# A change to a kernel

A Trainium2 kernel in raw Bass. Each change is traced through the code before it is run; then its result is given, and at the end why.

## The inputs

The reference program's inputs, by name, type and shape:

~~~text
x: float32 [3125, 128]
src: int32 [53125]
dst: int32 [53125]
edge_attr_32: float32 [53125, 32]
L0_gnn_W: float32 [128, 128]
L0_gnn_att: float32 [256]
L0_gnn_bias: float32 [128]
L1_gnn_Wq: float32 [128, 128]
L1_gnn_bq: float32 [128]
L1_gnn_Wk: float32 [128, 128]
L1_gnn_bk: float32 [128]
L1_gnn_Wv: float32 [128, 128]
L1_gnn_bv: float32 [128]
L1_gnn_We: float32 [32, 8]
L1_gnn_be: float32 [8]
L1_gnn_Wo: float32 [128, 128]
L1_gnn_bo: float32 [128]
L1_gnn_gamma: float32 [128]
L1_gnn_beta: float32 [128]
~~~

## The kernel

This version passes the check below. Parts that the changes do not touch are left out, as marked.

~~~python
from contextlib import ExitStack
import concourse.bass as bass
from concourse import mybir
F32 = mybir.dt.float32
BF16 = mybir.dt.bfloat16
I32 = mybir.dt.int32
ALU = mybir.AluOpType
ACT = mybir.ActivationFunctionType
AX = mybir.AxisListType
NODES, EDGES, F, ED, H = 3125, 53125, 128, 32, 8
DH = F // H
P = 128
BN = 125
BLOCKS = NODES // BN
TILES = -(-EDGES // P)
FULL = EDGES // P
REST = EDGES - FULL * P
GV = P // H
GROUPS = -(-(TILES + BLOCKS - 1) // GV)
VISITS = GROUPS * GV
USED = TILES + BLOCKS - 1
LASTQ = -(-(USED - (GROUPS - 1) * GV) // (P // 32))
QUARTERS = 4 * (GROUPS - 1) + LASTQ
SUMMED = QUARTERS * 4
UNROLL = 3
QV = 4
VP = 112
VK = VISITS // VP
# ... lines 29 to 39 left out
CHUNKS = [(s, min(3, BLOCKS - s)) for s in range(0, BLOCKS, 3)]
PAIRS = -(-BLOCKS // 2)
FOURS = -(-BLOCKS // 4)
# ... lines 43 to 48 left out
def gnn_kernel(nc, x, src, dst, edge_attr, w0, att, bias0, wq, bq, wk, bk, wv, bv, we, be, wo, bo, gamma,
               beta, out):
    ctx = ExitStack()
    def sb(name, shape, dt=F32):
        return ctx.enter_context(nc.sbuf_tensor(name, shape, dt))
    def sem(name):
        return ctx.enter_context(nc.semaphore(name))
    def wait(eng, s, value):
        if not isinstance(value, int) or value > 0:
            if isinstance(s, Signal):
                eng.wait_ge(s.s, s.base + value)
            else:
                eng.wait_ge(s, value)
    with ctx:
# ... lines 63 to 68 stand in the diff
        hn = sb("hn", [BN, BLOCKS, F])
        h0b = sb("h0b", [P, VISITS * H])
        h0 = h0b[0:BN, 0:BLOCKS * W0].rearrange("p (b f) -> p b f", f=W0)
        ebias = h0b[:, 0:VISITS * H].rearrange("p (v h) -> p v h", h=H)
        nd = sb("nd", [BN, BLOCKS, 2 * H])
        nd3 = sb("nd3", [BN, BLOCKS, 3, 2 * H], BF16)
        acc = sb("acc", [BN, BLOCKS, H * SLOT])
        qe = sb("qe", [P, VISITS * H])
        eb_nat = qe[:, 0:VISITS * H]
        q_sb = qe[0:BN, 0:BLOCKS * F].rearrange("p (b f) -> p b f", f=F)
        G = sb("G", [P, UNROLL, GV, W1])
        kv = G[0:BN, :, :, :].rearrange("p u v f -> p (u v f)")[:, 0:BLOCKS * W1].rearrange(
            "p (b f) -> p b f", f=W1)
        work = G[0:BN, :, :, :].rearrange("p u v f -> p (u v f)")[:, 0:BLOCKS * F].rearrange(
            "p (b f) -> p b f", f=F)
        work2 = G[0:BN, :, :, :].rearrange("p u v f -> p (u v f)")[:, BLOCKS * F:2 * BLOCKS * F].rearrange(
            "p (b f) -> p b f", f=F)
        bias_v = G[0:VP, :, :, :].rearrange("p u v f -> p (u v f)")[:, 8192:8192 + VK * P * H].rearrange(
            "p (k e h) -> p k e h", k=VK, h=H)
        rows_i = G[0:VP, :, :, :].rearrange("p u v f -> p (u v f)")[:, 0:VK * ROW].bitcast(I32).rearrange(
            "p (k r) -> p k r", k=VK)
        S = sb("S", [P, UNROLL, GV, BN])
        ST_ = sb("ST", [P, GV, P])
        ST = ST_[0:BN, :, :]
        ST_b = ST_[0:BN, :, :].rearrange("p v e -> p (v e)").bitcast(BF16)[:, 0:GV * P].rearrange("p (v e) -> p v e", v=GV)
        PV = sb("PV", [P, GV, H, SLOT])
        prod = sb("prod", [P, UNROLL, QV * F])
        attr_in = prod
        rows = sb("rows", [P, 2, VISITS])
        chain_pen = rows[0:H, :, :]
        offs = [rows[32 * k + 32:32 * k + 33, 0, :].bitcast(I32) for k in range(3)]
        def views(tensor, start, shapes):
            made, at = [], start
            for parts, shape, dt in shapes:
                size = 1
                for d in shape:
                    size *= d
                v = tensor[0:parts, at:at + size]
                if dt is not F32:
                    v = v.bitcast(dt)
                names = "abc"[:len(shape)]
                made.append(v.rearrange(f"p ({' '.join(names)}) -> p {' '.join(names)}", **dict(zip(names, shape)))
                            if len(shape) > 1 else v)
                at += size
# ... lines 113 to 121 stand in the diff
            (BN, (6, BLOCKS * H), F32), (VP, (VK, ROW), F32)))
        nst = nst_.rearrange("p k (b h) -> p k b h", h=H)
        pen = sb("pen", [P, GROUPS, P + 1], BF16)
        pcur = sb("pcur", [P, UNROLL, P + 1], BF16)
        idx_all = sb("idx_all", [P, VISITS], I32)
        lid = sb("lid", [P, VISITS])
        first_lid = sb("first_lid", [H, GROUPS])
        raw = sb("raw", [P, GV, H])
        sc = sb("sc", [P, GV, H])
        es = sb("es", [P, 2, GV, H])
# ... lines 132 to 135 left out
        D = sb("D", [H, UNROLL, 2, GV + 1])
# ... lines 137 to 147 left out
        attrT = sb("attrT", [P, QV * P])
        ident = sb("ident", [P, P])
        ones = sb("ones", [P, P])
# ... lines 151 to 158 stand in the diff
        Hsel = sb("Hsel", [P, H])
        E0 = sb("E0", [P, H])
        pad_i = sb("pad_i", [1, 2, P + 2], I32)
        FL = sb("FL", [TILES // QV, 2, QV])
        vstat = sb("vstat", [VP, 10, VK])
        tidx = sb("tidx", [VP, VK], I32)
        chain_b = sb("chain_b", [VP, 2, VK, H])
# ... lines 166 to 171 left out
        WeBD = sb("WeBD", [P, QV, H])
        rowv = sb("rowv", [BN, 7, F])
        be_r = sb("be_r", [P, H])
        st = sb("st", [BN, 6, BLOCKS])
        halves = sb("halves", [BN, BLOCKS, 6])
        mv = sb("mv", [BN, BLOCKS, 2])
        eps = sb("eps", [BN, 2])
        bank = [ctx.enter_context(nc.psum_tensor(f"bank{i}", [P, 512], F32)) for i in range(8)]
        tp = bank[0:2]
        ex = bank[2:4]
# ... lines 182 to 188 left out
        s_attr = [sem(f"attr_in{k}") for k in range(UNROLL)]
        s_rows = sem("rows_in")
        s_const = sem("constants")
        s_pool = sem("pool_done")
# ... lines 193 to 198 stand in the diff
        s_idx0 = sem("first_indices")
        s_watt, s_wps, s_wc = sem("att_blocks"), sem("weights_products"), sem("weights_ready")
# ... lines 201 to 207 left out
        LOOP_SEMS = dict(S_ready=QUARTERS, distances=QUARTERS, t_done=QUARTERS, st_ready=QUARTERS, expanded=QUARTERS, qk_done=0,
                         score_parts=GROUPS, scores_ready=GROUPS, es_ready=GROUPS, scoreT=GROUPS, esT_ready=GROUPS,
                         smax_ready=GROUPS, edge_scans=2 * GROUPS, rh_ready=GROUPS, hop1=GROUPS, x_done=GROUPS,
                         carry=GROUPS, u_done=GROUPS, hop2=GROUPS, cc_mul=GROUPS, cc_done=GROUPS, f_done=GROUPS,
                         m_done=GROUPS, dd_ready=2 * GROUPS, p_ready=GROUPS, ps_ready=GROUPS, pT=GROUPS, pcols=GROUPS,
                         pv_ready=QUARTERS, mm_done=SUMMED, acc_added=SUMMED, df=2 * GROUPS, r8_ready=GROUPS,
                         ohf_ready=GROUPS, al_mm=GROUPS, al_ready=GROUPS, rescaled=GROUPS,
                         pcur_ready=GROUPS)
# ... lines 216 to 222 left out
        L = [Layer(0), Layer(1)]
        s_gath = [[sem(f"gathered_{u}_{j}") for j in range(GV // QV)] for u in range(UNROLL)]
        a_T, a_Te, a_mm, a_out = sem("attrT_ps"), sem("attrT"), sem("bias_mm"), sem("bias_sb")
# ... lines 226 to 236 left out
        def run_groups(eng, step, behind=2):
            for g in range(UNROLL + 1):
                step(g, g % UNROLL, g // UNROLL, quarters(g), g > 0, quarters(g - 2))
            rounds = (GROUPS - 1) // UNROLL - 1
            with eng.Fori(1, rounds) as i:
                for k in range(UNROLL):
                    step(UNROLL * i + (1 + k), (1 + k) % UNROLL, i + (1 + k) // UNROLL, 4, True, 4)
            for g in range(UNROLL * rounds + 1, GROUPS + behind):
                step(g, g % UNROLL, g // UNROLL, quarters(g), g <= GROUPS, quarters(g - 2))
        def has_attr(g, new):
            return new > 0 and not (isinstance(g, int) and g >= AG)
        def attr_done(q):
            return min(q + 1, AG) if isinstance(q, int) else q + 1
        @block.sync
        def _(sp):
            x_v = x.rearrange("(b p) f -> p b f", p=BN)
            def load_x(k):
                b0, b1 = CHUNKS[X_PARTS[k][0]][0], sum(CHUNKS[X_PARTS[k][1] - 1])
                sp.dma_start(xs[:, b0:b1, :], x_v[:, b0:b1, :]).then_inc(s_x[k], 16)
            a = 96 * QV * P
            sp.dma_start(dst_nat[0:96, :], dst[0:a].rearrange("(p c) -> p c", p=96)).then_inc(s_dst, 16)
            sp.wait_ge(s_const, 1)
            b = 103 * QV * P
            sp.dma_start(dst_nat[96:103, :], dst[a:b].rearrange("(p c) -> p c", c=QV * P)).then_inc(s_dst, 16)
            sp.dma_start(dst_nat[103:104, 0:EDGES - b], dst[b:EDGES].rearrange("(a c) -> a c", a=1)).then_inc(s_dst, 16)
            for k in range(len(X_PARTS)):
                load_x(k)
            for k, w in enumerate((wq, wk, wv)):
                sp.dma_start(Wqkv[:, F * k:F * k + F], w).then_inc(s_w, 16)
            sp.dma_start(Wo[:, :], wo).then_inc(s_w, 16)
            sp.wait_ge(s_v, 1)
            for c in range(QV):
                sp.dma_start(WeBD[ED * c:ED * c + ED, c, :], we).then_inc(s_w, 16)
            for k, b in enumerate((bias0, bq, bk, bv, bo, gamma, beta)):
                sp.dma_start(rowv[:, k, :], b.rearrange("(a f) -> a f", a=1).to_broadcast([BN, F])).then_inc(s_w, 16)
            sp.dma_start(be_r[:, :], be.rearrange("(a f) -> a f", a=1).to_broadcast([P, H])).then_inc(s_w, 16)
            m = EDGES - 127 * TILES
            sp.dma_start(attr_tail[0:m, :], edge_attr[127 * TILES:EDGES, :]).then_inc(s_tail, 16)
            sp.dma_start(attr_tail[m:AG * ATTR_C, :], ones[0:AG * ATTR_C - m, 0:ED]).then_inc(s_tail, 16)
            sp.wait_ge(s_acc0, 1)
            sp.dma_start(bias_rows[TILES:TILES + 1, :], acc[0:1, :, :].rearrange("p b f -> p (b f)")[:, 0:P * H]).then_inc(s_bz, 16)
            table0_v = table0.rearrange("(b p) f -> p b f", p=BN)
# ... lines 279 to 287 stand in the diff
                to = attr_in[:, u, :]
                for lo, hi in ((0, 112), (112, 127)):
                    sp.dma_start(to[lo:hi, :],
                                 bass.AP(tensor=edge_attr.tensor, offset=lo * TILES * ED + g * (ATTR_C * ED),
                                         ap=[[TILES * ED, hi - lo], [1, ATTR_C * ED]])).then_inc(s_attr[u], 16)
                sp.dma_start(to[127:128, :], bass.AP(tensor=attr_tail.tensor, offset=g * (ATTR_C * ED),
                                                     ap=[[ATTR_C * ED, 1], [1, ATTR_C * ED]])).then_inc(s_attr[u], 16)
            run_groups(sp, step, behind=0)
            sp.wait_ge(a_out, AG)
            sp.dma_start(bias_rows.rearrange("t c -> (t c)")[0:P * TILES * H].rearrange("(p c) -> p c", p=P),
                         eb_nat[:, 0:TILES * H]).then_inc(s_ebout, 16)
            table1_v = table1.rearrange("(b p) f -> p b f", p=BN)
# ... lines 300 to 305 stand in the diff
                sp.dma_start(out_v[:, b0:b0 + nb, :], work[:, b0:b0 + nb, :]).then_inc(s_out, 16)
            sp.wait_ge(s_out, 16 * len(CHUNKS))
            sp.wait_ge(s_tab[0], 16 * len(CHUNKS))
            sp.wait_ge(s_tab[1], 16 * len(CHUNKS))
            sp.wait_ge(s_ebout, 16)
            sp.wait_ge(s_er, 160)
            sp.wait_ge(s_bz, 16)
        @block.gpsimd
        def _(pool):
            n = [0]
            Rep4 = Rep.rearrange("p r (v h) -> p r v h", h=H)
            def then(ins):
                n[0] += 1
                ins.then_inc(s_pool, 1)
                pool.wait_ge(s_pool, n[0])
            then(pool.memset(dst_nat[96:TILES // QV, :], NODES - 1))
# ... lines 322 to 327 left out
            pool.memset(ident[:, :], 0.0).then_inc(s_pool, 1)
# ... lines 329 to 332 left out
            pool.iota(iota_i[:, :], pattern=[[1, P]], base=0, channel_multiplier=0).then_inc(s_pool, 1)
            pool.iota(thr_i[:, :], pattern=[[BN, BLOCKS - 1]], base=BN, channel_multiplier=0).then_inc(s_pool, 1)
            pool.iota(vcol_i[:, :], pattern=[[VP, VK]], base=0, channel_multiplier=1).then_inc(s_pool, 1)
# ... lines 336 to 353 left out
            for k in range(VK):
                pool.indirect_dma_start(rows_i[:, k, :], None, edge_rows,
                                        bass.IndirectOffsetOnAxis(ap=tidx[:, k:k + 1], axis=0)).then_inc(s_rows, 16)
            pool.memset(acc[:, :, :], 0.0).then_inc(s_acc0, 1)
            def gathers(n, table, w):
                s = L[n]
                for g in range(GROUPS):
                    u = g % UNROLL
                    for j in range(quarters(g)):
                        if n == 1 and g == UNROLL - 1 and j == 0:
                            pool.wait_ge(s_ebt, VK * H)
                        wait(pool, s["pv_ready"], 4 * (g - UNROLL) + j + 1)
# ... lines 366 to 375 left out
            wait(pool, L[0]["pv_ready"], 4 * (GROUPS - 1))
            for k in range(VK):
                pool.indirect_dma_start(bias_v[:, k, :, :].rearrange("p e h -> p (e h)"), None, bias_rows,
                                        bass.IndirectOffsetOnAxis(ap=tidx[:, k:k + 1], axis=0)).then_inc(s_ebin, 16)
# ... lines 380 to 382 left out
        def _(act):
# ... lines 384 to 387 left out
            act.dma_start(edge_rows[1:FULL, P:ROW],
                          bass.AP(tensor=dst.tensor, offset=P - 1, ap=[[P, FULL - 1], [1, P + 2]])).then_inc(s_er, 16)
# ... lines 390 to 402 left out
            act.activation(WA[:, 0:F], sm[:, 0:F], ACT.Copy).then_inc(s_wc, 1)
            act.activation(WA[:, F:F + 2 * H], sm[:, F:F + 2 * H], ACT.Copy).then_inc(s_wc, 1)
# ... lines 405 to 414 left out
            def features0(n):
# ... lines 416 to 418 left out
                act.activation(h0[:, b0:b0 + nb, :], got[:, :, 0:W0], ACT.Copy).then_inc(L[0].sem["feat_out"], 1)
                act.activation(nd[:, b0:b0 + nb, 0:H], got[:, :, W0:W0 + H], ACT.Copy).then_inc(L[0].sem["feat_done"], 1)
# ... lines 421 to 428 left out
            act.activation(idx_all[:, 0:VISITS], tp[0][:, 0:VISITS], ACT.Copy).then_inc(s_vte, 1)
            act.activation(lid[:, :], tp[1][:, 0:VISITS], ACT.Copy).then_inc(s_vte, 1)
# ... lines 431 to 433 left out
            for k, w in enumerate((H * SLOT, F, 3 * 2 * H)):
                act.activation(offs[k], ex[0][0:1, 0:VISITS], ACT.Copy, scale=float(w)).then_inc(s_vte, 1)
            act.wait_ge(s_vt, 4)
            for k in range(2):
                to = chain_pen[:, k, :].rearrange("p (g v) -> p g v", v=GV)
                act.activation(to[:, :, ::-1] if k else to, bank[4 + k][0:H, 0:VISITS].rearrange("p (g v) -> p g v", v=GV),
                               ACT.Copy, scale=BIG).then_inc(s_vte, 1)
            act.wait_ge(s_vt, 5)
            act.activation(first_lid[:, :], sm[0:H, 256:256 + GROUPS], ACT.Copy).then_inc(s_vte, 1)
            for c in range(-(-GROUPS // 3)):
                ng = min(3, GROUPS - 3 * c)
                act.wait_ge(s_pent, c + 1)
                wait(act, s_penfree, c - 1)
                act.activation(prod[:, c % 2, 0:ng * (P + 2)], ms[c % 2][:, 0:ng * (P + 2)], ACT.Copy,
                               scale=BIG).then_inc(s_pene, 1)
# ... lines 449 to 459 stand in the diff
                        last = act.activation(S[:, u, v, :], iota_n[:, 0:BN], ACT.Abs,
                                              bias=lid[:, bass.ds(g * GV + v, 1)], scale=-1.0)
                    last.then_inc(s.sem["distances"], 1)
                    wait(act, s["distances"], 4 * g + j + 1)
                    act.activation(S[:, u, QV * j:QV * j + QV, :], S[:, u, QV * j:QV * j + QV, :], ACT.Relu,
                                   bias=ones[:, 0:1], scale=-1.0).then_inc(s.sem["S_ready"], 1)
                def step(g, u, i, new, mid, old):
                    q = g - 1
                    k = 2 - n
                    if new:
                        one_hot(g, u, 0)
                    if mid and n == 0:
                        wait(act, s["scoreT"], q + 1)
# ... lines 473 to 496 stand in the diff
                        act.activation(AL[:, :], sm[0:BN, 128:128 + H], ACT.Exp).then_inc(s.sem["al_ready"], 1)
                    if new:
                        wait(act, s["m_done"], g - UNROLL + 1)
                        if n == 0:
                            wait(act, s["ps_ready"], g - UNROLL + 1)
                        act.activation(pcur[:, u, :], pen_f[:, bass.ds(g * (P + 1), P + 1)], ACT.Copy).then_inc(s.sem["pcur_ready"], 1)
                    if mid:
                        wait(act, s["pT"], q + 1)
                        wait(act, s["mm_done"], GV * q)
                        act.activation(PV[:, :, :, DH:DH + k].rearrange("p v h k -> p (v h) k"),
                                       sT[:, 2 * P:(2 + k) * P].rearrange("p (k c) -> p c k", k=k), ACT.Copy).then_inc(s.sem["pcols"], 1)
                    if n == 0 and has_attr(g, new):
                        wait(act, a_mm, g + 1)
                        act.activation(eb_nat[:, bass.ds(g * (ATTR_C * H), ATTR_C * H)], sm[:, 256:256 + ATTR_C * H],
                                       ACT.Copy).then_inc(a_out, 1)
                run_groups(act, step)
            act.wait_ge(s_penfree, -(-GROUPS // 3))
            layer(0)
            for k in range(len(CHUNKS) + 1):
                if k < len(CHUNKS):
                    spread(L[1], k)
                if k:
                    normalised(L[1], k - 1, hn, xs, ACT.Relu)
                    b0, nb = CHUNKS[k - 1]
                    wait(act, L[1]["hT_ps"], k)
                    act.activation(HT_all[:, b0 * BN:(b0 + nb) * BN], tp[(k - 1) % 2][:, 0:nb * BN], ACT.Copy).then_inc(L[1].sem["hT"], 1)
            for h in range(H):
                act.wait_ge(s_ebt, VK * (h + 1))
                act.activation(ebias[:, :, h], tp[h % 2][:, 0:VISITS], ACT.Identity, bias=be_r[:, h:h + 1]).then_inc(s_ebe, 1)
            act.wait_ge(s_qmm, FOURS)
            layer(1)
            def msgs_transposed(n):
# ... lines 529 to 531 left out
                act.activation(HT[:, n % 2, 0:nb * BN], tp[n % 2][:, 0:nb * BN], ACT.Copy).then_inc(s_fTe, 1)
# ... lines 533 to 540 left out
        def _(pe):
# ... lines 542 to 547 left out
            pe.transpose(sm[:, 0:F], w0n[:, :], ident[:, :]).then_inc(s_wps, 1)
# ... lines 549 to 573 left out
            for k in range(VK):
                last = pe.transpose(tp[0][:, VP * k:VP * k + VP], rows_f[:, k, 0:P], iv)
            last.then_inc(s_vt, 1)
            pe.wait_ge(s_vlid, 1)
            for k in range(VK):
                last = pe.transpose(tp[1][:, VP * k:VP * k + VP], lid_v[:, k, :], iv)
            last.then_inc(s_vt, 1)
            for k in range(VK):
                last = pe.matmul(ex[0][0:1, VP * k:VP * k + VP], vstat[:, 5, k:k + 1], iv, start=True, stop=True)
            last.then_inc(s_vt, 1)
            for m in range(2):
                for k in range(VK):
                    last = pe.matmul(bank[4 + m][0:H, VP * k:VP * k + VP],
# ... lines 587 to 589 left out
            pe.matmul(sm[0:H, 256:256 + GROUPS], E0[:, :], lid[:, 0:VISITS:GV], start=True, stop=True).then_inc(s_vt, 1)
            pe.wait_ge(s_const, 3)
            pe.wait_ge(s_vte, 7)
            for c in range(-(-GROUPS // 3)):
                wait(pe, s_pene, c - 1)
                for g in range(3 * c, min(3 * c + 3, GROUPS)):
                    last = pe.matmul(ms[c % 2][:, (g % 3) * (P + 2):(g % 3 + 1) * (P + 2)],
                                     Rep[:, g % GK, :], rows_f[:, g // GK, P:ROW],
                                     start=True, stop=True)
                last.then_inc(s_pent, 1)
            def layer(n):
# ... lines 601 to 612 stand in the diff
                        wait(pe, s["qk_done"], 4 * g + j - 1)
                    elif j == 0:
                        wait(pe, s["es_ready"], g)
                    for k in range(QV):
                        v = QV * j + k
                        off = pe.snap(regs[v], min_val=0, max_val=(BLOCKS - 1) * width)
# ... lines 619 to 627 stand in the diff
                    if p == 0:
                        wait(pe, s["pcols"], r + 1)
# ... lines 630 to 632 left out
                    for k in range(2):
                        pe.matmul(ms[p % 2][0:BN, k * 256:k * 256 + H * SLOT], S[:, ur, 2 * p + k, :],
                                  PV[:, 2 * p + k, :, :].rearrange("p h k -> p (h k)"),
                                  start=True, stop=True).then_inc(s.sem["mm_done"], 1)
                def step(g, u, i, new, mid, old):
                    q = g - 1
                    if mid:
# ... lines 640 to 642 left out
                        if n == 0:
                            wait(pe, s["es_ready"], q + 1)
                            wait(pe, s["esT_ready"], q)
                            pe.transpose(sT[:, P:2 * P], es[:, 1, :, :].rearrange("p v h -> p (v h)"), ident[:, :])
# ... lines 647 to 653 stand in the diff
                        wait(pe, s["rh_ready"], q + 1)
                        wait(pe, s["x_done"], q)
                        wait(pe, s["u_done"], q)
                        wait(pe, s["al_ready"], q)
                        if n == 0:
                            wait(pe, a_out, attr_done(q))
                        pe.matmul(sm[0:H, 0:2 * GV], Hsel[:, :], RH[:, :, :].rearrange("p k v -> p (k v)"),
                                  start=True, stop=True).then_inc(s.sem["hop1"], 1)
# ... lines 662 to 668 stand in the diff
                        wait(pe, s["carry"], q + 1)
                        wait(pe, s["cc_mul"], q)
                        d = D[:, (u + 2) % UNROLL, :, :]
                        for k in range(2):
                            last = pe.matmul(sm[:, 64 + GV * k:64 + GV * k + GV], HselT[:, :, :].rearrange("p v h -> p (v h)"),
                                             d[:, k, k:k + GV], start=True, stop=True)
                        last.then_inc(s.sem["hop2"], 1)
# ... lines 676 to 689 stand in the diff
                        expand(g, 2)
                    if 2 * old > 5:
                        sums(g, u, 5)
                    if new > 3:
                        expand(g, 3)
                    if 2 * old > 6:
                        sums(g, u, 6)
                    if n == 0 and has_attr(g, new):
# ... lines 698 to 704 stand in the diff
                        if n == 0:
                            wait(pe, s["ps_ready"], q + 1)
                            pe.transpose(sT[:, 3 * P:4 * P], PS[:, :], ident[:, :])
                        pe.transpose(sT[:, 2 * P:3 * P], EP[:, 0, :], ident[:, :]).then_inc(s.sem["pT"], 1)
# ... lines 709 to 711 left out
                    if 2 * old > 7:
                        sums(g, u, 7)
                    if n == 0 and has_attr(g, new):
                        wait(pe, a_Te, g + 1)
                        wait(pe, a_out, g)
                        wait(pe, s["al_ready"], g)
                        for k in range(QV):
                            last = pe.matmul(sm[:, 256 + 32 * k:256 + 32 * k + 32], attrT[:, k * P:k * P + P],
                                             WeBD[:, :, :].rearrange("p c h -> p (c h)"), start=True, stop=True)
                        last.then_inc(a_mm, 1)
                run_groups(pe, step)
# ... lines 723 to 746 left out
            pe.wait_ge(s_ebin, 16 * VK)
            for h in range(H):
                wait(pe, s_ebe, h - 1)
                for k in range(VK):
                    pe.transpose(tp[h % 2][:, VP * k:VP * k + VP], bias_v[:, k, :, h], ident[0:VP, 0:VP]).then_inc(s_ebt, 1)
# ... lines 752 to 762 left out
            for n, (b0, nb) in enumerate(CHUNKS):
                pe.wait_ge(s_fin_on, n + 1)
                wait(pe, s_fTe, n - 1)
                for k in range(nb):
                    last = pe.transpose(tp[n % 2][:, k * BN:k * BN + BN], work2[:, b0 + k, :], ident[0:BN, 0:BN])
# ... lines 768 to 772 left out
        def _(ve):
            n_v = [0]
            def then(ins):
                n_v[0] += 1
                ins.then_inc(s_v, 1)
                ve.wait_ge(s_v, n_v[0])
            regs = [ve.alloc_register(f"ve_off{k}") for k in range(GV)]
            ve.memset(WeBD[:, :, :], 0.0).then_inc(s_v, 1)
            ve.memset(D[:, :, :, :], LOW).then_inc(s_v, 1)
            n_v[0] += 2
            ve.memset(eps[:, :], 1e-5).then_inc(s_eps, 1)
            nb_ = BLOCKS - 1
            t4 = TILES // QV
# ... lines 786 to 792 stand in the diff
                                  FL[:, :, :].unsqueeze(2).to_broadcast([t4, 2, nb_, QV]),
                                  thr_row[0:t4, :].unsqueeze(1).unsqueeze(3).to_broadcast([t4, 2, nb_, QV]), ALU.is_lt))
            ve.tensor_reduce(below.rearrange("p w b -> p (w b)"), before_, AX.X, ALU.add).then_inc(s_fl, 1)
            ve.tensor_scalar(vstat[:, 0, :], vcol[:, :], FAR, None, op0=ALU.subtract).then_inc(s_v, 1)
            ve.memset(cuts[:, 6, :], 0.0).then_inc(s_v, 1)
            ve.tensor_copy(iota_n[:, :], iota_i[:, :]).then_inc(s_v, 1)
            n_v[0] += 3
            ve.wait_ge(s_v, n_v[0])
            first_in, last_in, inside, rank, visit, tile = (cuts[:, k, :] for k in range(6))
            ve.wait_ge(s_cuts, 1)
            then(ve.tensor_copy(cuts[:, 0:2, :].rearrange("p w b -> p (w b)"), bank[2][0:VP, 0:2 * nb_]))
            then(ve.tensor_tensor(inside, first_in, last_in, ALU.subtract))
            then(ve.tensor_tensor_scan(rank, cuts[:, 6, :], inside, 0.0, ALU.add, ALU.add))
            then(ve.scalar_tensor_tensor(tile, inside, -FAR, last_in, op0=ALU.mult, op1=ALU.add))
            then(ve.tensor_tensor(visit, tile, rank, ALU.add))
            def visits_by_cut(to, limit, cut, op):
                then(ve.tensor_tensor(cmpb[:, VK * to:VK * to + VK, :], cut.unsqueeze(1).to_broadcast([VP, VK, nb_]),
                                      limit.unsqueeze(2).to_broadcast([VP, VK, nb_]), op))
            visits_by_cut(0, vstat[:, 0, :], visit, ALU.is_le)
            then(ve.tensor_reduce(vstat[:, 1, :], cmpb[:, 0:VK, :], AX.X, ALU.add))
            then(ve.tensor_tensor(vstat[:, 2, :], vcol[:, :], vstat[:, 1, :], ALU.subtract))
# ... lines 814 to 816 left out
            for k in range(2):
                ve.tensor_scalar(attblk[:, k * H:k * H + H], headmask[:, :], attc[:, k:k + 1], None, op0=ALU.mult).then_inc(s_v, 1)
            n_v[0] += 2
            ve.wait_ge(s_v, n_v[0])
# ... lines 821 to 841 left out
            def transposed0(n):
# ... lines 843 to 845 left out
                ve.tensor_copy(HT[:, n % 2, 0:nb * BN], tp[n % 2][:, 0:nb * BN]).then_inc(L[0].sem["hT"], 1)
            def visit_blocks():
# ... lines 848 to 851 left out
                ve.tensor_reduce(vstat[:, 5, :], cmpb[:, VK:2 * VK, :], AX.X, ALU.add).then_inc(s_v, 1)
                n_v[0] += 1
                then(ve.tensor_reduce(vstat[:, 6, :], cmpb[:, 2 * VK:3 * VK, :], AX.X, ALU.add))
                then(ve.tensor_tensor(vstat[:, 1, :], vstat[:, 1, :], vstat[:, 5, :], ALU.add))
                then(ve.tensor_tensor(vstat[:, 1, :], vstat[:, 1, :], vstat[:, 6, :], ALU.subtract))
                then(ve.tensor_scalar(vstat[:, 5, :], vstat[:, 1, :], float(BLOCKS - 1), None, op0=ALU.min))
                then(ve.tensor_scalar(vstat[:, 6, :], vstat[:, 5, :], float(BN), None, op0=ALU.mult))
            def visit_rows():
                ve.wait_ge(s_rows, 16 * VK)
                ve.tensor_copy(rows_f[:, :, :], rows_i[:, :, :]).then_inc(s_rowsf, 1)
                ve.wait_ge(s_rowsf, 1)
                ve.tensor_tensor(vstat[:, 7, :], rows_f[:, :, P], rows_f[:, :, 2 * P], ALU.subtract).then_inc(s_v, 1)
                ve.tensor_tensor(vstat[:, 8, :], rows_f[:, :, P + 1], rows_f[:, :, 2 * P + 1], ALU.subtract).then_inc(s_v, 1)
                n_v[0] += 2
                then(ve.tensor_tensor(lid_v[:, :, :], rows_f[:, :, P + 1:2 * P + 1],
                                      vstat[:, 6, :].unsqueeze(2).to_broadcast([VP, VK, P]), ALU.subtract))
# ... lines 868 to 873 stand in the diff
                        if k == c0:
                            ve.wait_ge(s_x[part], 16)
# ... lines 876 to 890 left out
            ve.scalar_tensor_tensor(nd[:, :, H:2 * H], nst[:, 0, :, :], SLOPE, nst[:, 0, :, :], op0=ALU.mult,
                                    op1=ALU.max).then_inc(s_v, 1)
            n_v[0] += 1
            ve.wait_ge(s_v, n_v[0])
# ... lines 895 to 900 left out
            ve.tensor_reduce(Hsel[:, :], ident[:, :].rearrange("p (v h) -> p h v", h=H), AX.X, ALU.add).then_inc(s_v, 1)
            ve.tensor_scalar(Wqkv[:, 0:F], Wqkv[:, 0:F], DH ** -0.5, None, op0=ALU.mult).then_inc(s_v, 1)
            n_v[0] += 2
            then(ve.tensor_scalar(rowv[:, 1, :], rowv[:, 1, :], DH ** -0.5, None, op0=ALU.mult))
            for c in range(-(-GROUPS // 3)):
                ng = min(3, GROUPS - 3 * c)
# ... lines 907 to 909 left out
            ve.wait_ge(s_penfree, -(-GROUPS // 3))
            ve.wait_ge(s_vte, 8)
            ve.wait_ge(s_bz, 16)
            def layer(n):
# ... lines 914 to 916 left out
                def step(g, u, i, new, mid, old):
                    q, r = g - 1, g - 2
                    uq, ur = (u + 2) % UNROLL, (u + 1) % UNROLL
# ... lines 920 to 923 left out
                    off = []
                    def load_offsets(k):
                        if old:
# ... lines 927 to 932 stand in the diff
                        ve.wait_ge(s_gath[u][j], gathered(n, u, j, i))
                        wait(ve, s["expanded"], 4 * g + j + 1)
                        wait(ve, s["score_parts"], 4 * g + j - 1)
                        ve.tensor_tensor(prod[:, j % 2, :].rearrange("p (v f) -> p v f", v=QV),
                                         ex[j % 2][:, :].rearrange("p (v f) -> p v f", v=QV),
                                         G[:, u, QV * j:QV * j + QV, 0:F], ALU.mult).then_inc(s.sem["qk_done"], 1)
                    def qk_sum(j):
                        if j >= new or n == 0:
                            return
                        wait(ve, s["qk_done"], 4 * g + j + 1)
                        wait(ve, s["scores_ready"], g)
# ... lines 944 to 949 stand in the diff
                        for j in range(new):
                            ve.wait_ge(s_gath[u][j], gathered(n, u, j, i))
                        wait(ve, s["es_ready"], g + 1)
                        wait(ve, s["scores_ready"], g)
                        ve.tensor_tensor(raw[:, :, :], es[:, 0, :, :],
                                         G[:, u, :, F:W0], ALU.add).then_inc(s.sem["score_parts"], 1)
                    def scores():
                        if not new:
                            return
                        wait(ve, s["score_parts"], 4 * g + new if n else g + 1)
                        wait(ve, s["scoreT"], g)
# ... lines 961 to 963 left out
                        else:
                            ve.tensor_tensor(sc[:, :, :].rearrange("p v h -> p (v h)"), raw[:, :, :].rearrange("p v h -> p (v h)"),
                                             ebias[:, :, :].rearrange("p v h -> p (v h)")[:, bass.ds(g * P, P)],
                                             ALU.add).then_inc(s.sem["scores_ready"], 1)
                    def loop_max():
                        if not mid or n == 1:
                            return
                        wait(ve, s["scoreT"], q + 1)
# ... lines 972 to 974 left out
                    def edge_scans():
# ... lines 976 to 980 left out
                        else:
                            wait(ve, s["scoreT"], q + 1)
# ... lines 983 to 1014 left out
                    def outer_columns():
# ... lines 1016 to 1020 left out
                        ve.tensor_reduce(CC[:, :], CCM[:, :, :], AX.X, ALU.add).then_inc(s.sem["cc_done"], 1)
# ... lines 1022 to 1034 left out
                    def differences():
# ... lines 1036 to 1045 left out
                        ve.tensor_scalar(OHF[:, :], iota_n[0:H, 0:BN], first_lid[:, bass.ds(q, 1)], None, op0=ALU.is_equal).then_inc(s.sem["ohf_ready"], 1)
# ... lines 1047 to 1051 left out
                    def shrink_heads():
# ... lines 1053 to 1056 left out
                        ve.tensor_scalar(R8[:, :], ident[0:H, 0:H], DF[:, 1:2], None, op0=ALU.mult).then_inc(s.sem["r8_ready"], 1)
# ... lines 1058 to 1063 left out
                    def weigh(j):
                        if j >= old:
# ... lines 1066 to 1069 left out
                        rows = G[:, ur, QV * j:QV * j + QV, c0:c0 + F].rearrange("p v (h d) -> p v h d", h=H)
                        ve.tensor_tensor(PV[:, QV * j:QV * j + QV, :, 0:DH], rows,
                                         PV[:, QV * j:QV * j + QV, :, DH:DH + 1].to_broadcast([P, QV, H, DH]), ALU.mult).then_inc(s.sem["pv_ready"], 1)
                    def rescale():
                        if not old:
# ... lines 1075 to 1077 left out
                        a = acc_f[:, bass.ds(off[0], H * SLOT)].rearrange("p (h k) -> p h k", h=H)
                        ve.tensor_tensor(a, a, AL[:, :].unsqueeze(2).to_broadcast([BN, H, SLOT]), ALU.mult).then_inc(s.sem["rescaled"], 1)
                    def add(v):
                        if v >= old * QV:
# ... lines 1082 to 1085 left out
                            wait(ve, s["mm_done"], GV * r + v + 2)
                        wait(ve, s["acc_added"], GV * r + v)
# ... lines 1088 to 1093 stand in the diff
                    loop_max()
                    weigh(1)
# ... lines 1096 to 1105 stand in the diff
                    add(3)
                    outer_columns()
                    add(4)
# ... lines 1109 to 1114 stand in the diff
                    add(7)
                    shrink()
                    qk_product(0)
                    add(8)
# ... lines 1119 to 1124 stand in the diff
                    qk_sum(1)
                    add(11)
                    qk_product(2)
                    add(12)
# ... lines 1129 to 1134 stand in the diff
                    add(15)
                    scores()
                    if n == 0 and isinstance(g, int) and g == 1:
                        then(ve.tensor_tensor(xs[:, :, :], xs[:, :, :], rowv[:, 0, :].unsqueeze(1).to_broadcast([BN, BLOCKS, F]), ALU.add))
                run_groups(ve, step)
# ... lines 1140 to 1149 left out
            def loop_norms(b):
                then(ve.tensor_tensor(nst[:, 0, b, :], lsum[:, b, :], pself[:, b, :], ALU.add))
                ve.scalar_tensor_tensor(nst[:, 2, b, :], nst[:, 0, b, :], 0.0, pself[:, b, :], op0=ALU.is_equal,
                                        op1=ALU.add).then_inc(s_v, 1)
                n_v[0] += 1
                then(ve.scalar_tensor_tensor(nst[:, 3, b, :], nst[:, 0, b, :], 0.0, nst[:, 0, b, :], op0=ALU.is_equal,
# ... lines 1156 to 1260 left out
~~~

## The check

Each version is built for the chip and then run in the instruction-level simulator with its race detector on. The run must end, and the outputs must be finite and agree with the reference within bounds. A version can fail by a data race, a semaphore race, a deadlock, NaN or inf, wrong values, a read of memory that it has not written, or a refusal by the build. The simulator fills memory that was never written with NaN and refuses most reads of bytes that still belong to an earlier tile.

## Change 1, to the kernel above

~~~diff
--- before.py
+++ after.py
@@ -63,6 +63,7 @@
         edge_rows = nc.dram_tensor("edge_rows", (TILES + 1, ROW), I32, kind="Internal").ap()
         bias_rows = nc.dram_tensor("bias_rows", (TILES + 1, P * H), F32, kind="Internal").ap()
         attr_tail = nc.dram_tensor("attr_tail", (AG * ATTR_C, ED), F32, kind="Internal").ap()
+        lid_rows = nc.dram_tensor("lid_rows", (VISITS, P), BF16, kind="Internal").ap()
         table0 = nc.dram_tensor("table0", (NODES, W0), F32, kind="Internal").ap()
         table1 = nc.dram_tensor("table1", (NODES, W1), F32, kind="Internal").ap()
         xs = sb("xs", [BN, BLOCKS, F])
@@ -113,9 +114,11 @@
             return made
         S_flat = S[:, :, :, :].rearrange("p k v n -> p (k v n)")
         HT_all = S_flat[:, 0:BLOCKS * BN]
-        dst_nat, before_, below, cuts, lid_v, cmpb, iota_i = views(S_flat, 0, (
+        dst_nat, before_, below, cuts, lid_v, cmpb, iota_i, lid_b_ = views(S_flat, 0, (
             (TILES // QV, (QV * P,), I32), (TILES // QV, (2 * (BLOCKS - 1), QV), F32), (TILES // QV, (2, BLOCKS - 1), F32),
-            (VP, (7, BLOCKS - 1), F32), (VP, (VK, P), F32), (VP, (3 * VK, BLOCKS - 1), F32), (P, (P,), I32)))
+            (VP, (7, BLOCKS - 1), F32), (VP, (VK, P), F32), (VP, (3 * VK, BLOCKS - 1), F32), (P, (P,), I32),
+            (VP, (VK * P // 2,), F32)))
+        lid_b = lid_b_.bitcast(BF16).rearrange("p (k e) -> p k e", k=VK)
         HT, Rep = views(ST_[:, :, :].rearrange("p v e -> p (v e)"), 0, (
             (P, (2, 3 * BN), F32), (VP, (GK, GV * H), F32)))
         nst_, rows_f = views(PV[:, :, :, :].rearrange("p v h k -> p (v h k)"), 0, (
@@ -151,8 +154,11 @@
         iota_n = sb("iota_n", [P, P])
         thr_row = sb("thr_row", [P, BLOCKS - 1])
         thr_i = sb("thr_i", [P, BLOCKS - 1], I32)
-        vcol = sb("vcol", [VP, VK])
-        vcol_i = sb("vcol_i", [VP, VK], I32)
+        vcol_ = sb("vcol", [P, VK])
+        vcol_i = sb("vcol_i", [P, VK], I32)
+        vcol, node = vcol_[0:VP, :], vcol_[0:BN, 0:1]
+        ones_b = sb("ones_b", [P, BN], BF16)
+        lid_ring = sb("lid_ring", [32 * (UNROLL - 1) + 1, GV * P], BF16)
         headmask = sb("headmask", [P, H])
         Vsel = sb("Vsel", [P, GV])
         HselT = sb("HselT", [H, GV, H])
@@ -193,6 +199,8 @@
         s_v = sem("vector_done")
         s_fl, s_cuts = sem("tiles_below"), sem("tiles_below_summed")
         s_tidx, s_rowsf, s_vlid = sem("tile_index"), sem("rows_as_float"), sem("visit_ids")
+        s_lidb, s_lidout = sem("row_ids"), sem("row_ids_out")
+        s_lid = [sem(f"row_ids_in{u}") for u in range(UNROLL)]
         s_vt, s_vte = sem("visit_transposes"), sem("visit_copies")
         s_pent, s_pene = sem("pen_spread"), sem("pen_copied")
         s_penfree = sem("pen_bank_free")
@@ -279,9 +287,21 @@
             for n, (b0, nb) in enumerate(CHUNKS):
                 wait(sp, L[0]["feat_out"], n + 1)
                 sp.dma_start(table0_v[:, b0:b0 + nb, :], h0[:, b0:b0 + nb, :]).then_inc(s_tab[0], 16)
+            sp.wait_ge(s_lidb, 1)
+            sp.dma_start(lid_rows.rearrange("(k p) e -> p k e", p=VP), lid_b).then_inc(s_lidout, 16)
+            sp.wait_ge(s_lidout, 16)
+            def load_ids(n, g, u):
+                wait(sp, L[n]["t_done"], 4 * (g - UNROLL + 1))
+                sp.dma_start(lid_ring[32 * u:32 * u + 1, :],
+                             lid_rows.rearrange("v e -> (v e)")[bass.ds(g * (GV * P), GV * P)].rearrange("(a c) -> a c", a=1)
+                             ).then_inc(s_lid[u], 16)
+            for g in range(UNROLL):
+                load_ids(0, g, g)
             sp.wait_ge(s_tail, 32)
             sp.wait_ge(s_penfree, -(-GROUPS // 3))
             def step(g, u, i, new, mid, old):
+                if not (isinstance(g, int) and g < UNROLL):
+                    load_ids(0, g, u)
                 if not has_attr(g, new):
                     return
                 wait(sp, a_T, g - UNROLL + 1)
@@ -300,6 +320,8 @@
             for n, (b0, nb) in enumerate(CHUNKS):
                 wait(sp, s_kvb, -(-(b0 + nb) // 2))
                 sp.dma_start(table1_v[:, b0:b0 + nb, :], kv[:, b0:b0 + nb, :]).then_inc(s_tab[1], 16)
+            wait(sp, L[0]["t_done"], QUARTERS)
+            run_groups(sp, lambda g, u, i, new, mid, old: load_ids(1, g, u), behind=0)
             out_v = out.rearrange("(b p) f -> p b f", p=BN)
             for n, (b0, nb) in enumerate(CHUNKS):
                 sp.wait_ge(s_res, n + 1)
@@ -449,11 +471,6 @@
             def layer(n):
                 s = L[n]
                 pen_f = pen[:, :, :].rearrange("p g e -> p (g e)")
-                def evac(g, j):
-                    wait(act, s["t_done"], 4 * g + j + 1)
-                    wait(act, s["expanded"], 4 * (g - 1) + j + 1)
-                    act.activation((ST if n else ST_b)[:, QV * j:QV * j + QV, :],
-                                   tp[j % 2][0:BN, :].rearrange("p (v e) -> p v e", v=QV), ACT.Copy).then_inc(s.sem["st_ready"], 1)
                 def one_hot(g, u, j):
                     wait(act, s["mm_done"], GV * (g - UNROLL + 1))
                     for v in range(QV * j, QV * j + QV):
@@ -473,24 +490,17 @@
                         wait(act, s["dd_ready"], 2 * q)
                         act.activation(esT[:, :], sT[:, P:2 * P], ACT.Copy).then_inc(s.sem["esT_ready"], 1)
                     if new:
-                        for j in range(new):
-                            if j + 1 < new:
-                                one_hot(g, u, j + 1)
-                            evac(g, j)
+                        for j in range(1, new):
+                            one_hot(g, u, j)
                     if mid:
                         wait(act, s["dd_ready"], k * (q + 1))
                         wait(act, s["pT"], q)
                         act.activation(EP[:, 0:k, :], DD[:, 0:k, :], ACT.Exp).then_inc(s.sem["p_ready"], 1)
                     if new:
-                        if n == 0:
-                            wait(act, s["expanded"], 4 * g + new)
-                            wait(act, s["scoreT"], g)
-                            wait(act, s["score_parts"], g)
-                            act.activation(es[:, :, :, :], ex[0][:, 0:GV * 2 * H].rearrange("p (v k h) -> p k v h", k=2, h=H), ACT.Copy).then_inc(s.sem["es_ready"], 1)
                         if n == 0 and has_attr(g, new):
                             wait(act, a_T, g + 1)
                             wait(act, a_mm, g)
-                            act.activation(attrT[:, :], ex[1][:, :], ACT.Copy).then_inc(a_Te, 1)
+                            act.activation(attrT[:, :], tp[0][:, :], ACT.Copy).then_inc(a_Te, 1)
                     if mid:
                         wait(act, s["al_mm"], q + 1)
                         wait(act, s["rescaled"], q)
@@ -601,12 +611,14 @@
                 s = L[n]
                 width = F if n else 3 * 2 * H
                 nodes = q_sb.rearrange("p b f -> p (b f)") if n else nd3[:, :, :, :].rearrange("p b k f -> p (b k f)")
-                def one_hot_T(g, u, j):
-                    wait(pe, s["S_ready"], 4 * g + j + 1)
+                def spread_ids(g, u, i, j):
+                    if j == 0:
+                        pe.wait_ge(s_lid[u], 16 * (i + 1 + n * len(range(u, GROUPS, UNROLL))))
                     wait(pe, s["st_ready"], 4 * g + j - 1)
-                    for k in range(QV):
-                        last = pe.transpose(tp[j % 2][0:BN, k * P:k * P + P], S[:, u, QV * j + k, :], ident[:, :])
-                    last.then_inc(s.sem["t_done"], 1)
+                    if n == 0 and j == 0:
+                        wait(pe, a_Te, attr_done(g - 1))
+                    pe.matmul(tp[j % 2][0:BN, :], ones_b[32 * u:32 * u + 1, :], lid_ring[32 * u:32 * u + 1, j * QV * P:(j + 1) * QV * P],
+                              start=True, stop=True).then_inc(s.sem["t_done"], 1)
                 def expand(g, j):
                     wait(pe, s["st_ready"], 4 * g + j + 1)
                     if n:
@@ -619,9 +631,8 @@
                         if n:
                             last = pe.matmul(ex[j % 2][:, k * F:k * F + F], ST[:, v, :], nodes[:, bass.ds(off, F)], start=True, stop=True)
                             continue
-                        for part in range(3):
-                            last = pe.matmul(ex[0][:, v * 2 * H:(v + 1) * 2 * H], ST_b[:, v, :],
-                                             nodes[:, bass.ds(off + part * 2 * H, 2 * H)], start=part == 0, stop=part == 2)
+                        last = pe.matmul(ex[v // 8][:, v % 8 * width:(v % 8 + 1) * width], ST_b[:, v, :],
+                                         nodes[:, bass.ds(off, width)], start=True, stop=True)
                     last.then_inc(s.sem["expanded"], 1)
                 def sums(g, u, p):
                     r, ur = g - 2, (u + 1) % UNROLL
@@ -647,7 +658,7 @@
                         pe.transpose(sT[:, 0:P], sc[:, :, :].rearrange("p v h -> p (v h)"), ident[:, :]).then_inc(s.sem["scoreT"], 1)
                     if new:
                         pe.load(regs, offs[1 if n else 2][:, bass.ds(g * GV, GV)])
-                        one_hot_T(g, u, 0)
+                        spread_ids(g, u, i, 0)
                     if 2 * old > 0:
                         sums(g, u, 0)
                     if mid:
@@ -662,7 +673,7 @@
                     if 2 * old > 1:
                         sums(g, u, 1)
                     if new:
-                        one_hot_T(g, u, 1)
+                        spread_ids(g, u, i, 1)
                     if mid:
                         wait(pe, s["x_done"], q + 1)
                         wait(pe, s["u_done"], q + 1)
@@ -676,14 +687,14 @@
                     if 2 * old > 2:
                         sums(g, u, 2)
                     if new > 2:
-                        one_hot_T(g, u, 2)
+                        spread_ids(g, u, i, 2)
                     if 2 * old > 3:
                         sums(g, u, 3)
                     if new:
                         expand(g, 0)
                         expand(g, 1)
                     if new > 3:
-                        one_hot_T(g, u, 3)
+                        spread_ids(g, u, i, 3)
                     if 2 * old > 4:
                         sums(g, u, 4)
                     if new > 2:
@@ -698,7 +709,7 @@
                         pe.wait_ge(s_attr[u], 48 * (i + 1))
                         wait(pe, a_Te, g)
                         for k in range(QV):
-                            last = pe.transpose(ex[1][:, k * P:k * P + P], attr_in[:, u, k * P:k * P + P], ident[:, :])
+                            last = pe.transpose(tp[0][:, k * P:k * P + P], attr_in[:, u, k * P:k * P + P], ident[:, :])
                         last.then_inc(a_T, 1)
                     if mid:
                         wait(pe, s["p_ready"], q + 1)
@@ -786,7 +797,9 @@
             ve.wait_ge(s_const, 2)
             ve.tensor_copy(thr_row[:, :], thr_i[:, :]).then_inc(s_v, 1)
             n_v[0] += 1
-            then(ve.tensor_copy(vcol[:, :], vcol_i[:, :]))
+            ve.memset(ones_b[:, :], 1.0).then_inc(s_v, 1)
+            n_v[0] += 1
+            then(ve.tensor_copy(vcol_[:, :], vcol_i[:, :]))
             ve.wait_ge(s_dst, 48)
             then(ve.tensor_copy(FL[:, :, :], dst_nat[:, :].rearrange("p (k c) -> p c k", k=QV)[:, ::P - 1, :]))
             then(ve.tensor_tensor(before_.rearrange("p (w b) k -> p w b k", w=2),
@@ -868,6 +881,7 @@
                 then(ve.tensor_copy(chain_b[:, :, :, :].rearrange("p m k h -> p (m k) h"),
                                     vstat[:, 7:9, :].rearrange("p m k -> p (m k)").unsqueeze(2).to_broadcast([VP, 2 * VK, H])))
                 ve.sem_inc(s_vlid, 1)
+                ve.tensor_copy(lid_b, lid_v[:, :, :]).then_inc(s_lidb, 1)
             for k in range(len(CHUNKS) + 2):
                 if k < len(CHUNKS):
                     for part, (c0, c1) in enumerate(X_PARTS):
@@ -927,6 +941,14 @@
                             half = regs[k * GV // 2:(k + 1) * GV // 2]
                             ve.load(half, offs[0][:, bass.ds(r * GV + k * (GV // 2), GV // 2)])
                             off.extend(ve.snap(x, min_val=0, max_val=(BLOCKS - 1) * H * SLOT) for x in half)
+                    def node_rows(j):
+                        if j >= new:
+                            return
+                        wait(ve, s["t_done"], 4 * g + j + 1)
+                        wait(ve, s["expanded"], 4 * (g - 1) + j + 1)
+                        ve.tensor_scalar((ST if n else ST_b)[:, QV * j:QV * j + QV, :],
+                                         tp[j % 2][0:BN, :].rearrange("p (v e) -> p v e", v=QV), node, None,
+                                         op0=ALU.is_equal).then_inc(s.sem["st_ready"], 1)
                     def qk_product(j):
                         if j >= new or n == 0:
                             return
@@ -944,6 +966,17 @@
                         ve.tensor_reduce(raw[:, QV * j:QV * j + QV, :].rearrange("p v h -> p (v h)"),
                                          prod[:, j % 2, :].rearrange("p (c d) -> p c d", d=DH), AX.X,
                                          ALU.add).then_inc(s.sem["score_parts"], 1)
+                    def part_sum(half):
+                        if n == 1 or 2 * half >= new:
+                            return
+                        wait(ve, s["expanded"], 4 * g + min(2 * half + 2, new))
+                        wait(ve, s["scoreT"], g)
+                        wait(ve, s["score_parts"], g)
+                        last = ve.tensor_reduce(es[:, :, 8 * half:8 * half + 8, :].rearrange("p k v h -> p v k h"),
+                                                ex[half][:, 0:8 * 6 * H].rearrange("p (v t k h) -> p v k h t", v=8, t=3, k=2),
+                                                AX.X, ALU.add)
+                        if 2 * half + 2 >= new:
+                            last.then_inc(s.sem["es_ready"], 1)
                     def score_sum():
                         if not new or n == 1:
                             return
@@ -1088,6 +1121,7 @@
                         a = acc_f[:, bass.ds(off[v], H * SLOT)]
                         o = ms[v % 4 // 2][0:BN, (v % 2) * 256:(v % 2) * 256 + H * SLOT]
                         ve.tensor_tensor(a, a, o, ALU.add).then_inc(s.sem["acc_added"], 1)
+                    node_rows(0)
                     load_offsets(0)
                     weigh(0)
                     load_offsets(1)
@@ -1096,10 +1130,12 @@
                     edge_scans()
                     rescale()
                     edge_maxima()
+                    node_rows(1)
                     add(0)
                     visit_scans()
                     add(1)
                     carry()
+                    node_rows(2)
                     add(2)
                     weigh(2)
                     outer_maxima()
@@ -1109,6 +1145,7 @@
                     forward_maxima()
                     add(5)
                     node_maxima()
+                    node_rows(3)
                     add(6)
                     differences()
                     weigh(3)
@@ -1119,6 +1156,7 @@
                     shrink_heads()
                     qk_sum(0)
                     add(9)
+                    part_sum(0)
                     qk_product(1)
                     add(10)
                     loop_weights()
@@ -1129,6 +1167,7 @@
                     qk_sum(2)
                     add(13)
                     qk_product(3)
+                    part_sum(1)
                     score_sum()
                     add(14)
                     qk_sum(3)
~~~

### Trace

1. Inventory, in the diff's order.
 - New DRAM tensor `lid_rows` (VISITS, P) bf16.
 - A new view `lid_b` is appended to the views over `S_flat`, after `iota_i`.
 - `vcol_`/`vcol_i` grow to 128 partitions. New: `node`, `ones_b` [P,125] bf16, `lid_ring` [65,2048] bf16.
 - New semaphores `s_lidb`, `s_lidout`, `s_lid[3]`.
 - SP: stores `lid_b` to `lid_rows`, waits `s_lidout`, and loads ring rows per group in both layers.
 - ACT: `evac` goes, with its waits on `t_done` and `expanded`. The `es` copy goes too, and `attrT` now reads `tp[0]`.
 - PE: `one_hot_T` becomes `spread_ids` (a K=1 matmul into `tp[j % 2]`). Layer 0 `expand` uses `ex[0]` and `ex[1]`, and the attr transposes go to `tp[0]`.
 - VE: memset of `ones_b`, copy to `lid_b`, `node_rows` and `part_sum`.

2. Constants. TILES = 416, USED = 440, GROUPS = 28, VISITS = 448, VK = 4, LASTQ = 2. New SBUF per partition is 4096 bytes for `lid_ring` and 250 for `ones_b`; the total cannot be formed from the printed lines.

3. Does the bf16 id lose anything? Ids 0 to 124 are exact in bf16, and an outside id rounds to a negative value or one that stays above 124. `lid_rows` as "(k p) e" puts visit 112k+p at row 112k+p, matching `tp[1][:, VP * k:...]`. Group g reads 2048 elements from g*2048, and the last ends at 28*2048 = 448*128. The indexing holds.

4. Is `node` right? `vcol_i` is an iota with `channel_multiplier=1` and base 0, so column 0 on partition p is p, and 128 partitions are now written through `vcol_`. The compare reads PSUM and writes SBUF on the Vector engine, which may do both. Legal.

5. `spread_ids` operands: partitions 0, 32 and 64 for both `ones_b` and `lid_ring`, K=1. The output is 125 partitions by 512 fp32, one bank exactly. The wait for u=0 in layer 0 is 16(i+1). In layer 1 it adds 16*len(range(0,28,3)) = 160, matching 10 loads. For u=1 and u=2 the addition is 9 loads, 144. Ring reuse for g=3 waits `t_done` >= 4, all reads of group 0. These counts agree.

6. Can `node_rows` deadlock against PE? For a middle g, `node_rows(1)` needs `t_done` 4g+2. PE issues it after hop1, which needs `rh_ready`, and the VE calls for scans and edge maxima precede `node_rows(1)`. `node_rows(2)` follows `carry()`, which is what hop2 waits for. `spread_ids(3)` follows sums 3 and expand 0 and 1, which need `st_ready` 4g+2, already given, and adds already queued on VE ahead of `node_rows(3)`. The printed order gives no cycle.

7. Banks. Layer 0 `expand` writes `ex[v // 8]` with eight blocks of 48 = 384 columns. `part_sum(0)` waits for `expanded` 4g+2 and `part_sum(1)` for 4g+4, so each reads a finished bank. Its reduction views t=3 with k=2, h=8, matching 3*2*H. The next group's `expand` at j=0 waits `es_ready` g. Attr transposes into `tp[0]` follow `expand(g, 2)`, which waits `st_ready` 4g+3, so quarter 2 has been read. The next `spread_ids(…, 0)` waits `a_Te` through `attr_done(g - 1)` = g. Closed.

8. Where does `lid_b` live? Adding the views over `S_flat` in float32 words: `dst_nat` 512, `before_` 2*24*4 = 192, `below` 48, `cuts` 7*24 = 168, `lid_v` 512, `cmpb` 12*24 = 288, `iota_i` 128. The sum is 1848. `lid_b` takes 256 more words, 1848 to 2104, on partitions 0 to 111. It fits in the 6000 words of S, but those words are S itself: visit 14 of slot 0 is 1750 to 1875, visit 15 is 1875 to 2000, and slot 1's visit 0 is 2000 to 2125.

9. Who reads `lid_b`, and who next writes those words? The reader is the DMA `sp.dma_start(lid_rows..., lid_b).then_inc(s_lidout, 16)`, issued by SP after all the `feat_out` waits and `s_lidb`. The next writer is ACT in layer 0: `last = act.activation(S[:, u, v, :], iota_n..., ACT.Abs, ...)`. In step 0 ACT runs `one_hot(0, 0, 0)` for visits 0 to 3, then `for j in range(1, new): one_hot(g, u, j)`, reaching visits 14 and 15 at j=3.

10. Is that write ordered behind the DMA's read? `one_hot` waits `mm_done` at GV*(0-3+1), negative, so `wait` emits nothing. Its other wait is ACT's own `distances`. `mid` is false at g=0. Only `act.wait_ge(s_penfree, 10)` stands before `layer(0)`. The removed `evac(g, j)` held the one wait in this stretch on `t_done`; with it, `one_hot(…, 3)` would sit behind PE's ids, hence behind `s_lid` and `s_lidout`. It is gone.

11. Could `s_penfree` carry the DMA's completion? `s_lidout` is waited on only by SP. After that wait SP signals through `s_lid[u]`, waited on by PE in `spread_ids` inside its layer, and `s_attr`, also inside the layer. The pen chain (`s_pent` from PE, `s_pene` from ACT, then the bank release) precedes those layer waits, so it cannot know of the transfer. VE wrote `lid_b` earlier in its queue, which orders the producer but not the DMA read. The increment line of `s_penfree` is left out, but the new semaphores have no use outside the hunks.

12. Does any later path close it for slot 1? In step 1, `one_hot(1, 1, 0)` writes words 2000 to 2500 before ACT's `scoreT` wait, over `lid_b` words 2000 to 2104. That has no ordering either. The Trainium skill says a DMA's data is known to be complete only once its semaphore has its full count, and ACT never learns that count.

13. Weighing. Counts, banks, value precision and queue order close. What remains is SP's read of `lid_b` against ACT's write of `S[:, 0, 14:16, :]` on the same bytes of partitions 0 to 111. No semaphore joins them, so a race detector should report this pair at the start of layer 0 whatever the timing. Wrong ids would be only a possible consequence. The forecast is a data race.

Verdict before the run: it fails with a data race (chance of passing: 6 in 100).

### Result

The version failed with a data race.

~~~text
RaceCondition: Single-core race (core 0)
WRITE(S) without proper synchronization with prior op READ(S) that updates row_ids_out to 16, but this WRITE only waited on row_ids_out >= 0. The prior op is SDMA packets on HWDGE queue of SP (qSPDynamicHW) engines 0,1,2,3,4,5,6,7,8,9,10,11,12,13,14,15 (#35 on engine 0).
Prior Instruction I-100 :  SP DMACopy wait:S[row_ids]>=1 out=[dt.bfloat16@lid_rows_set:[[128, 112], [14336, 4], [1, 128]]] in=[dt.bfloat16@S_set+3696:[[12000, 112], [128, 4], [1, 128]]] queue=qSPDynamicHW mode=Copy oob_is_err=True cce_op=AluOpType.bypass single_packet=False ant_dge_precooked=True  update:S[row_ids_out]+=16
Current Instruction I-3389 : ACT Activation out=[dt.float32@S_set+1750:[[6000, 128], [1, 125]]] in=[dt.float32@iota_n_set:[[128, 128], [1, 125]], dt.float32@lid_set+14:[[448, 128], [1, 1]], -1, 0] func=ActivationFunctionType.Abs 
~~~

## Trying a fix

Steps 9 to 12 found it: I-100 is the `lid_b` store, I-3389 ACT's visit 14 write at word 1750, and ACT never waits on `s_lidout`. PE also lost `S_ready`, which carried ACT's `s_ebe`, before `tp` and `ebias` reuse in layer 1; the left-out lines may hold another wait.

~~~diff
--- before.py
+++ after.py
@@ -522,4 +522,5 @@
                 run_groups(act, step)
             act.wait_ge(s_penfree, -(-GROUPS // 3))
+            act.wait_ge(s_lidout, 16)
             layer(0)
             for k in range(len(CHUNKS) + 1):
@@ -610,4 +611,6 @@
             def layer(n):
                 s = L[n]
+                if n:
+                    pe.wait_ge(s_ebe, H)
                 width = F if n else 3 * 2 * H
                 nodes = q_sb.rearrange("p b f -> p (b f)") if n else nd3[:, :, :, :].rearrange("p b k f -> p (b k f)")
~~~

The full count of 16 puts every `S` write of layer 0 behind the store, whose inputs need nothing from ACT's layer. PE's wait for eight `s_ebe` counts needs only its earlier transposes; `t_done` then carries it to VE. No cycle or space is added. The remaining risk is another order that `evac` used to carry, likely the `HT_all` reads in left-out lines. A pass is the likelier outcome. Chance of passing: 73 in 100.

The patched version passed the check.

The pass confirms that ACT's wait cures the race in the simulator; the patched version was not run on a chip. ACT's wait gives up overlap of the store with visits 0 to 13. The `s_ebe` wait rests on a guess at left-out lines, was not tested alone and may be more order than needed. "needs only its earlier transposes" is false: it also needs ACT's eight `ebias` copies, which read `be_r`.

## Why change 1 failed

The rule is in the Trainium skill's DMA page: only the full count of 16 shows that all of a DMA's data has landed. ACT's writes to the words of `lid_b` therefore need that count, directly or through a chain.

Before the change the same Abs line wrote the same words, but no DMA read them.

A chip lacks the same ordering and could store overwritten ids in `lid_rows`. Whether its timing would ever do so is not run.

The trace in hindsight. The forecast of a data race was right, by the right cause. Steps 8 to 10 decided it.

Step 12 is false: "That has no ordering either." In step 0 ACT runs `wait(act, a_T, g + 1)`. PE raises `a_T` after `spread_ids(g, u, i, 0)`, which waits for `s_lid[0]` at 16, and SP issues that load only after `sp.wait_ge(s_lidout, 16)`. Slot 1's words are therefore ordered; only visits 14 and 15 of slot 0 race. The step's closing "ACT never learns that count" is false for the same reason: ACT learns it through `a_T`, but only after it has written those two visits.

Step 7 says `attr_done(g - 1)` "= g"; for a Python integer it is min(g, AG).

Step 13 says that the banks close, but the trace never looks at `tp` at the start of layer 1. In the printed lines PE's last wait there is for six counts of `s_ebe`, so ACT's last two `ebias` copies out of `tp` are not ordered before the first `spread_ids` writes of layer 1. The left-out lines may hold another wait, and no run shows this pair.

Step 11 leaned on a left-out `s_penfree` increment; the result settles that doubt. Step 6 rests partly on left-out producer lines, and the patched version shows no deadlock in the simulator.

To carry over. When a new DMA reads a scratch view that aliases a working buffer, find the first later writer of those words on each engine and check that it waits, directly or through a chain, for that DMA's full count, especially where the change also removes waits from that writer.
